# A change to a kernel

A Trainium2 kernel in Tile for eight cores. Each change is traced through the code before it is run; then its result is given, and at the end why.

## The inputs

From the reference program:

~~~python
kernel_name = 'mk_xattn_seq_d1_seqx_r2_4a6faf'
~~~

The reference program's inputs, by name, type and shape, before any split over the cores:

~~~text
x: bfloat16 [2, 2048, 512]
ctx_1024: bfloat16 [2, 77, 512]
L0_xattn_enc_in_w: bfloat16 [1536, 512]
L0_xattn_enc_in_b: bfloat16 [1536]
L0_xattn_enc_out_w: bfloat16 [512, 512]
L0_xattn_enc_out_b: bfloat16 [512]
L0_xattn_enc_ff1_w: bfloat16 [2048, 512]
L0_xattn_enc_ff1_b: bfloat16 [2048]
L0_xattn_enc_ff2_w: bfloat16 [512, 2048]
L0_xattn_enc_ff2_b: bfloat16 [512]
L0_xattn_enc_n1_s: bfloat16 [512]
L0_xattn_enc_n1_b: bfloat16 [512]
L0_xattn_enc_n2_s: bfloat16 [512]
L0_xattn_enc_n2_b: bfloat16 [512]
L0_xattn_enc_rel: bfloat16 [256, 16]
L0_xattn_dec_sa_in_w: bfloat16 [1536, 512]
L0_xattn_dec_sa_in_b: bfloat16 [1536]
L0_xattn_dec_sa_out_w: bfloat16 [512, 512]
L0_xattn_dec_sa_out_b: bfloat16 [512]
L0_xattn_dec_ca_in_w: bfloat16 [1536, 512]
L0_xattn_dec_ca_in_b: bfloat16 [1536]
L0_xattn_dec_ca_out_w: bfloat16 [512, 512]
L0_xattn_dec_ca_out_b: bfloat16 [512]
L0_xattn_dec_ff1_w: bfloat16 [2048, 512]
L0_xattn_dec_ff1_b: bfloat16 [2048]
L0_xattn_dec_ff2_w: bfloat16 [512, 2048]
L0_xattn_dec_ff2_b: bfloat16 [512]
L0_xattn_dec_n1_s: bfloat16 [512]
L0_xattn_dec_n1_b: bfloat16 [512]
L0_xattn_dec_n2_s: bfloat16 [512]
L0_xattn_dec_n2_b: bfloat16 [512]
L0_xattn_dec_n3_s: bfloat16 [512]
L0_xattn_dec_n3_b: bfloat16 [512]
L0_xattn_dec_rel_self: bfloat16 [256, 16]
L0_xattn_dec_rel_cross: bfloat16 [256, 16]
~~~

## The kernel

This version passes the check below.

~~~python
import concourse.bass as bass
import concourse.tile as tile
from concourse import mybir
from concourse.masks import make_identity
BF = mybir.dt.bfloat16
F32 = mybir.dt.float32
AF = mybir.ActivationFunctionType
ALU = mybir.AluOpType
GROUPS = [list(range(8))]
D, H, T, NCTX = 512, 16, 2048, 77
EPS = 1e-6
SCALE = 32.0 ** -0.5
PRE = "L0_xattn_"
def input_shard_spec():
    all8 = ("core_a", "core_b", "hbm")
    return {
        PRE + "enc_ff1_w": (all8, None),
        PRE + "enc_ff1_b": (all8,),
        PRE + "enc_ff2_w": (all8, None),
        PRE + "enc_ff2_b": (all8,),
        PRE + "enc_rel": (None, all8),
    }
def kernel(tc, ins, outs):
    with (
        tc.sbuf_pool(name="const", bufs=1) as cp,
        tc.sbuf_pool(name="work", bufs=2) as wp,
        tc.psum_pool(name="psum", bufs=1) as pp,
        tc.tile_pool(name="dram", bufs=1, space=bass.MemoryType.DRAM) as dp,
    ):
        _emit(tc, ins, outs, cp, wp, pp, dp)
def _emit(tc, ins, outs, cp, wp, pp, dp):
    nc = tc.nc
    W = {k[len(PRE):]: v for k, v in ins.items() if k.startswith(PRE)}
    x, ctx, out = ins["x"], ins["ctx_1024"], outs[0]
    mm, act, dve, pool = nc.tensor.matmul, nc.scalar, nc.vector, nc.gpsimd
    psp = nc.sync.partition_id()
    pga = nc.gpsimd.partition_id()
    def ct(name, shape, dt=BF):
        return cp.tile(shape, dt, name=name)
    def wt(name, shape, dt=BF, bufs=None):
        return wp.tile(shape, dt, name=name, tag=name, bufs=bufs)
    epg = tc.sbuf_pool(name="enc", bufs=1)
    ep = epg.__enter__()
    late = {}
    def et(name, shape, dt=BF, bufs=None, tag=None):
        return ep.tile(shape, dt, name=name, tag=tag or name, bufs=bufs)
    def qt(name, shape, dt=BF, bufs=1):
        return late["p"].tile(shape, dt, name=name, tag=name, bufs=bufs)
    def pm(name="m"):
        return pp.tile([128, 512], F32, name=name, tag="m", bufs=2)
    def pmb(name="mb"):
        return pp.tile([128, 1024], BF, name=name, tag="m", bufs=2)
    act.preload_act_table_set("natural_log_exp_and_others")
    ident = ct("ident", [128, 128])
    make_identity(nc, ident[:])
    anti = ct("anti", [128, 128])
    pool.memset(anti[:], 0.0)
    pool.affine_select(
        out=anti[:], in_=anti[:], compare_op=ALU.not_equal, fill=1.0, base=-127, pattern=[[1, 128]], channel_multiplier=1
    )
    ones = ct("ones", [128, 32])
    dve.memset(ones[:], 1.0)
    mhalf = ct("mhalf", [128, 8], F32)
    dve.memset(mhalf[:], -0.5)
    okc = ct("okc", [128, 9], F32)
    dve.memset(okc[:], 1.0)
    xs = []
    xflat = x[:, :, :].rearrange("b t d -> (b t) d")
    vraw = [ct(f"vraw{k}", [128, 128]) for k in range(2)]
    vTf = [ct(f"vTf{k}", [128, 128], F32) for k in range(2)]
    vTb = [ct(f"vTb{k}", [128, 128]) for k in range(2)]
    for k in range(2):
        dve.memset(vraw[k][:], 0.0)
    ncol = [0, 0]
    col = {}
    def vec(eng, name, src, n, k=1):
        c0 = ncol[k]
        ncol[k] += n
        col[name] = (k, c0)
        eng.dma_start(out=vraw[k][c0:c0 + n, 0:src.shape[-1]], in_=src)
    def rows(ap):
        return ap.rearrange("(c p) -> c p", p=128)
    def load_x(j):
        t = et("xs", [128, 4, D], BF, 3)
        xs.append(t)
        src = xflat[bass.ds((psp % 2) * T + 512 * j, 512), :].rearrange("(t p) d -> p t d", p=128)
        if j == 0:
            for t0 in range(0, 4, 2):
                nc.sync.dma_start(out=t[:, t0:t0 + 2, :], in_=src[:, t0:t0 + 2, :])
        else:
            nc.sync.dma_start(out=t[:], in_=src)
    relr = et("relr", [128, 2, 96])
    dve.memset(relr[:], 0.0)
    nc.sync.dma_start(
        out=relr[:, :, 32:36],
        in_=W["dec_rel_self"][:, :].rearrange("(u p) h -> p u h", p=128)[:, :, bass.ds((psp // 2) * 4, 4)],
    )
    nc.scalar.dma_start(out=relr[:, :, 0:2], in_=W["enc_rel"][:, :].rearrange("(u p) h -> p u h", p=128))
    nc.scalar.dma_start(out=relr[:, :, 64:80], in_=W["dec_rel_cross"][:, :].rearrange("(u p) h -> p u h", p=128))
    load_x(0)
    vec(nc.scalar, "n1s", rows(W["dec_n1_s"][:]), 4, 0)
    vec(nc.scalar, "n1b", rows(W["dec_n1_b"][:]), 4, 0)
    vec(nc.sync, "sab", W["dec_sa_in_b"][:].rearrange("(t r) -> t r", t=3)[:, bass.ds((psp // 2) * 128, 128)], 3, 0)
    wsn = et("wsn", [128, 3, D])
    nc.sync.dma_start(
        out=wsn[:],
        in_=W["dec_sa_in_w"][:, :].rearrange("(t r) d -> r t d", t=3)[bass.ds((psp // 2) * 128, 128)],
    )
    bvb = ct("bvb", [128, 128])
    nc.sync.dma_start(
        out=bvb[:], in_=W["dec_sa_in_b"][bass.ds((psp // 2) * 128 + 1024, 128)].partition_broadcast(128)
    )
    cx = et("cx", [NCTX, 2, D])
    wen = et("wen", [64, 3, D])
    ebv = et("ebv", [NCTX, 64])
    def loads2():
        load_x(1)
        nc.sync.dma_start(out=cx[:], in_=ctx[:, :, :].rearrange("b k d -> k b d"))
        nc.sync.dma_start(
            out=wen[:], in_=W["enc_in_w"][:, :].rearrange("(t r) d -> r t d", t=3)[bass.ds(psp * 64, 64)]
        )
        load_x(2)
        vec(nc.gpsimd, "eb", W["enc_in_b"][:].rearrange("(t r) -> t r", t=3)[:, bass.ds(pga * 64, 64)], 3)
        nc.gpsimd.dma_start(out=ebv[:], in_=W["enc_in_b"][bass.ds(pga * 64 + 1024, 64)].partition_broadcast(NCTX))
        for nm, src in (
            ("en1s", "enc_n1_s"), ("en1b", "enc_n1_b"), ("en2s", "enc_n2_s"), ("en2b", "enc_n2_b"),
            ("n2s", "dec_n2_s"), ("n2b", "dec_n2_b"), ("n3s", "dec_n3_s"), ("n3b", "dec_n3_b"),
        ):
            vec(nc.gpsimd, nm, rows(W[src][:]), 4)
        vec(nc.gpsimd, "ef1b", rows(W["enc_ff1_b"][:]), 2)
        vec(nc.gpsimd, "ef2b", W["enc_ff2_b"][:].unsqueeze(0), 1)
        vec(nc.gpsimd, "cab", rows(W["dec_ca_in_b"][:]), 12)
        vec(nc.gpsimd, "f1b", rows(W["dec_ff1_b"][:]), 16)
    def bcast(name, src, n=128, mk=ct):
        t = mk(name, [n, D])
        nc.gpsimd.dma_start(out=t[:], in_=src.partition_broadcast(n))
        return t
    def tr_load(name, src, mk=ct):
        r, c = src.shape
        t = mk(name, [128, c // 128, r])
        nc.sync.dma_start_transpose(out=t[:], in_=src)
        return t
    def vec_transpose(k):
        ps = pmb()
        nc.tensor.transpose(ps[:, 0:128], vraw[k][:], ident[:])
        dve.tensor_copy(vTf[k][:], ps[:, 0:128])
        dve.tensor_copy(vTb[k][:], ps[:, 0:128])
    def V(name, c=0, n=1):
        k, c0 = col[name]
        return vTf[k][:, c0 + c:c0 + c + n]
    def Vb(name, c=0, n=1):
        k, c0 = col[name]
        return vTb[k][:, c0 + c:c0 + c + n]
    def ln_stats(srcs, name, bufs=None, fast=False):
        n = len(srcs)
        p = srcs[0].shape[0]
        mv = wt(name + "mv", [128, n, 2], F32, bufs)
        for i, s in enumerate(srcs):
            st = wt(name + "st", [128, 6], F32, bufs)
            dve.bn_stats(out=st[0:p, :], in_=s)
            dve.bn_aggr(out=mv[0:p, i, :], in_=st[0:p, :])
        rs = wt(name + "rs", [128, n], F32, bufs)
        ve = wt(name + "ve", [128, n], F32, bufs)
        dve.tensor_scalar(ve[0:p, :], mv[0:p, :, 1], EPS, None, ALU.add)
        if fast:
            act.activation(ve[0:p, :], ve[0:p, :], AF.Ln)
            act.activation(rs[0:p, :], ve[0:p, :], AF.Exp, scale=-0.5)
        else:
            pool.tensor_tensor(rs[0:p, :], ve[0:p, :], mhalf[0:p, 0:n], ALU.pow)
        return mv, rs
    def ln_apply(dst, src, mv, rs, i):
        p = src.shape[0]
        dve.tensor_scalar(dst, src, mv[0:p, i, 0:1], rs[0:p, i:i + 1], ALU.subtract, ALU.mult)
    wsr = et("wsr", [128, 4, 384])
    wsf = ct("wsf", [128, 4, 384])
    sbias = ct("sbias", [128, 2], F32)
    svb = ct("svb", [128, 128], F32)
    def self_weights():
        vec_transpose(0)
        for c in range(4):
            ps = pmb()
            for t in range(3):
                nc.tensor.transpose(ps[:, t * 128:(t + 1) * 128], wsn[:, t, c * 128:(c + 1) * 128], ident[:])
            act.activation(wsr[:, c, :], ps[:, 0:384], AF.Copy)
            dve.tensor_scalar(wsf[:, c, :], wsr[:, c, :], V("n1s", c), None, ALU.mult)
        for t in range(2):
            ps = pm()
            for c in range(4):
                mm(ps[:, 0:1], lhsT=wsr[:, c, t * 128:(t + 1) * 128], rhs=Vb("n1b", c), start=c == 0, stop=c == 3)
            dve.tensor_scalar(sbias[:, t:t + 1], ps[:, 0:1], V("sab", t), None, ALU.add)
        n1bb = et("n1bb", [128, 4, 128])
        dve.tensor_copy(n1bb[:], Vb("n1b", 0, 4).unsqueeze(2).to_broadcast([128, 4, 128]))
        ps = pm()
        for c in range(4):
            mm(ps[:, 0:128], lhsT=n1bb[:, c, :], rhs=wsr[:, c, 256:384], start=c == 0, stop=c == 3)
        dve.tensor_tensor(svb[:], ps[:, 0:128], bvb[:], ALU.add)
    qT = ct("qT", [128, T])
    kT = ct("kT", [128, T])
    vS = ct("vS", [128, 16, 128])
    def qkv(j):
        first = j == 0
        src = [xs[j][:, t, :] for t in range(4)]
        xn = et("xn", [128, 4, D], BF, 2)
        for t2 in range(2):
            mv, rs = ln_stats(src[2 * t2:2 * t2 + 2], "ln1", fast=first)
            for t in range(2):
                ln_apply(xn[:, 2 * t2 + t, :], src[2 * t2 + t], mv, rs, t)
            yield
        if first:
            self_weights()
        xT = et("xT", [128, 4, 512], BF, 2)
        for cc in range(2):
            ps = pmb()
            for c2 in range(2):
                c = 2 * cc + c2
                for t in range(4):
                    nc.tensor.transpose(
                        ps[:, c2 * 512 + t * 128:c2 * 512 + (t + 1) * 128], xn[:, t, c * 128:(c + 1) * 128], ident[:]
                    )
            if first:
                act.activation(xT[:, 2 * cc:2 * cc + 2, :], ps[:].rearrange("p (a b) -> p a b", a=2), AF.Copy)
            else:
                dve.tensor_copy(xT[:, 2 * cc:2 * cc + 2, :], ps[:].rearrange("p (a b) -> p a b", a=2))
            yield
        for t, dst in ((1, kT), (0, qT)):
            ps = pm()
            for c in range(4):
                mm(ps[:], lhsT=wsf[:, c, t * 128:(t + 1) * 128], rhs=xT[:, c, :], start=c == 0, stop=c == 3)
            if first and t == 0:
                act.activation(dst[:, 512 * j:512 * (j + 1)], ps[:], AF.Identity, bias=sbias[:, t:t + 1])
            else:
                dve.tensor_scalar(dst[:, 512 * j:512 * (j + 1)], ps[:], sbias[:, t:t + 1], None, ALU.add)
            yield
        ps = pm()
        for t in range(4):
            for c in range(4):
                mm(
                    ps[:, t * 128:(t + 1) * 128], lhsT=xT[:, c, t * 128:(t + 1) * 128], rhs=wsf[:, c, 256:384],
                    start=c == 0, stop=c == 3,
                )
        dve.tensor_tensor(
            vS[:, 4 * j:4 * j + 4, :], ps[:].rearrange("p (a b) -> p a b", a=4),
            svb[:].unsqueeze(1).to_broadcast([128, 4, 128]), ALU.add,
        )
        yield
    LU, LS = 608, 384
    uD = dp.tile([96, LU], BF, name="uD")
    sD = dp.tile([32, LS], BF, name="sD")
    Tself = ct("Tself", [128, 4, 256])
    Tenc = ct("Tenc", [NCTX, 2, NCTX])
    Tcr = ct("Tcr", [NCTX, H, 64])
    def flip(dst, src):
        p, n = src.shape
        ps = pm()
        mm(ps[0:p, 0:n], lhsT=anti[0:p, 128 - p:128], rhs=src, start=True, stop=True)
        dve.tensor_copy(dst, ps[0:p, 0:n])
    def rel_tables():
        ps = pmb()
        for u in range(2):
            nc.tensor.transpose(ps[0:96, u * 128:(u + 1) * 128], relr[:, u, :], ident[:])
        emb = et("emb", [96, 256], F32)
        dve.tensor_copy(emb[:], ps[0:96, 0:256])
        nf = ct("nf", [96, 1], F32)
        dve.tensor_scalar(nf[:], emb[:, 127:128], -1.0, None, ALU.mult)
        ex = et("ex", [96, 256], BF)
        act.activation(ex[:], emb[:], AF.Exp, bias=nf[:, 0:1])
        U = et("U", [96, LU])
        dve.memset(U[:], 1.0)
        rg = et("rg", [96, 256], F32)
        rh = et("rh", [96, 256], F32)
        dve.tensor_scalar(rg[:], emb[:], nf[:, 0:1], 35.0, ALU.add, ALU.is_le)
        dve.tensor_scalar(rh[:], emb[:], nf[:, 0:1], -35.0, ALU.add, ALU.is_ge)
        dve.tensor_tensor(rg[:], rg[:], rh[:], ALU.mult)
        dve.tensor_reduce(okc[0:96, 8:9], rg[:], axis=mybir.AxisListType.X, op=ALU.min)
        ssb = et("ssb", [32, LS])
        dve.memset(ssb[:], 0.0)
        dve.memset(ssb[:, 254:LS], 1.0)
        dve.tensor_copy(ssb[:, 127:128], ex[32:64, 128:129])
        dve.tensor_copy(ssb[:, 128:255], ex[32:64, 1:128])
        nc.sync.dma_start(out=sD[:], in_=ssb[:])
        a = sD[:]
        fs = et("fs", [128, 4, 256], BF, tag="fx")
        nc.sync.dma_start(out=fs[:], in_=bass.AP(a.tensor, a.offset, [[1, 128], [LS, 4], [1, 256]]))
        for hp in range(2):
            flip(Tself[:, 2 * hp:2 * hp + 2, :].rearrange("p a b -> p (a b)"), fs[:, 2 * hp:2 * hp + 2, :].rearrange("p a b -> p (a b)"))
        e = ex[64:96, 128:205]
        rev = bass.AP(e.tensor, e.offset + 76, [list(e.ap[0]), [-1, 77]])
        dve.tensor_copy(U[64:96, 0:77], rev)
        dve.tensor_copy(U[64:96, 77:204], ex[64:96, 1:128])
        e = emb[0:32, 1:77]
        rev = bass.AP(e.tensor, e.offset + 75, [list(e.ap[0]), [-1, 76]])
        dve.tensor_copy(U[0:32, 0:76], rev)
        dve.tensor_copy(U[0:32, 76:153], emb[0:32, 128:205])
        nc.sync.dma_start(out=uD[:], in_=U[:])
        a = uD[:]
        fe = et("fe", [NCTX, 2, NCTX], BF)
        nc.sync.dma_start(out=fe[:], in_=bass.AP(a.tensor, a.offset, [[1, NCTX], [LU, 2], [1, NCTX]]))
        flip(Tenc[:].rearrange("p a b -> p (a b)"), fe[:].rearrange("p a b -> p (a b)"))
        fc = et("fc", [NCTX, H, 64], BF, tag="fx")
        nc.sync.dma_start(out=fc[:], in_=bass.AP(a.tensor, a.offset + 64 * LU + psp * 64, [[1, NCTX], [LU, H], [1, 64]]))
        for hp in range(2):
            flip(Tcr[:, 8 * hp:8 * hp + 8, :].rearrange("p a b -> p (a b)"), fc[:, 8 * hp:8 * hp + 8, :].rearrange("p a b -> p (a b)"))
    a2a = [ct(f"a2a{j}", [128, 8, 64]) for j in range(4)]
    def check_d(ld, p, n, c):
        t = wt("ck", [128, 512], F32, 1)
        dve.tensor_scalar(t[0:p, 0:n], ld, -28.0, None, ALU.is_ge)
        dve.scalar_tensor_tensor(
            out=t[0:p, 0:n], in0=ld, scalar=44.0, in1=t[0:p, 0:n], op0=ALU.is_le, op1=ALU.mult
        )
        dve.tensor_reduce(okc[0:p, c:c + 1], t[0:p, 0:n], axis=mybir.AxisListType.X, op=ALU.min)
    def att_scores(j, i):
        qs = 128 * max(i - 4 * j, 0)
        r = i - 4 * j
        P2 = []
        for pr in range(2):
            S = pp.tile([128, 2, 512], F32, name="S", tag="S", bufs=2)
            for hh in range(2):
                h = 2 * pr + hh
                mm(
                    S[:, hh, qs:512], lhsT=kT[32 * h:32 * h + 32, i * 128:(i + 1) * 128],
                    rhs=qT[32 * h:32 * h + 32, 512 * j + qs:512 * (j + 1)], start=True, stop=True,
                    tile_position=(32 * h, 0),
                )
            P = wt("P", [128, 2, 512], BF, 6)
            act.activation(P[:, :, qs:512], S[:, :, qs:512], AF.Exp, scale=SCALE)
            if r >= -1:
                t0, n = (128, 128) if r < 0 else (0, min(256, 512 - qs))
                dve.tensor_tensor(
                    P[:, :, qs:qs + n], P[:, :, qs:qs + n], Tself[:, 2 * pr:2 * pr + 2, t0:t0 + n], ALU.mult
                )
            P2.append(P)
        return P2
    acc = {}
    def att_values(j, i, P2):
        qs = 128 * max(i - 4 * j, 0)
        last = 4 * j + 3
        if i == 0:
            acc["O"] = pp.tile([128, 512], F32, name="O", tag="O")
            acc["D"] = pp.tile([128, 512], F32, name="Dn", tag="Dn")
        O, Dn = acc["O"], acc["D"]
        for h in range(4):
            mm(
                O[32 * h:32 * h + 32, qs:512], lhsT=vS[:, i, 32 * h:32 * h + 32], rhs=P2[h // 2][:, h % 2, qs:512],
                start=i == 0, stop=i == last, tile_position=(0, 32 * h),
            )
        for h in range(4):
            mm(
                Dn[32 * h:32 * h + 32, qs:512], lhsT=ones[:], rhs=P2[h // 2][:, h % 2, qs:512],
                start=i == 0, stop=i == last, tile_position=(0, 32 * h),
            )
        if i == last:
            on = wt("on", [128, 8, 64])
            normalize(on[:].rearrange("p a b -> p (a b)"), O[:], Dn[:], 128, 512, j)
            exchange(a2a[j][:], on[:], rearrange="R p S f -> S p R f")
    def normalize(dst, o, d, p, n, c):
        ld = wt("ld", [128, 512], F32, 1)
        act.activation(ld[0:p, 0:n], d, AF.Ln)
        rr = wt("rr", [128, 512], F32)
        act.activation(rr[0:p, 0:n], ld[0:p, 0:n], AF.Exp, scale=-1.0)
        dve.tensor_tensor(dst, o, rr[0:p, 0:n], ALU.mult)
        check_d(ld[0:p, 0:n], p, n, c)
    def exchange(dst, src, **kw):
        with tc.collective(replica_groups=GROUPS, shared_outs=[dst], sems=1) as cc:
            (recv,) = cc.sems
            inc = cc.remote_dma_broadcast_einops(dst, src, remote_sem=recv, **kw)
            cc.wait_inc(recv, inc, acquire=[dst])
    NB = 2 * NCTX
    kcT = ct("kcT", [128, 4, 2, NCTX])
    vc = ct("vc", [NCTX, 2, D])
    def affine_T(src_bf, sname, bname, dst):
        for cc in range(2):
            ps = pmb()
            for c2 in range(2):
                for b in range(2):
                    o0 = c2 * 512 + b * NCTX
                    c = 2 * cc + c2
                    tgt = ps[:, c2 * 512 + b * 78:c2 * 512 + b * 78 + NCTX]
                    nc.tensor.transpose(tgt, src_bf[:, b, c * 128:(c + 1) * 128], ident[0:NCTX, 0:NCTX])
            for c2 in range(2):
                c = 2 * cc + c2
                sv = ps[:, c2 * 512:c2 * 512 + 156].rearrange("p (b k) -> p b k", b=2)[:, :, 0:NCTX]
                dv = dst[:, c, :].rearrange("p (b k) -> p b k", b=2)
                if sname is None:
                    dve.tensor_copy(dv, sv)
                else:
                    dve.tensor_scalar(dv, sv, V(sname, c), V(bname, c), ALU.mult, ALU.add)
    def encoder():
        mv, rs = ln_stats([cx[:, b, :] for b in range(2)], "eln")
        cn = et("cn", [NCTX, 2, D], BF, 2, "c2")
        for b in range(2):
            ln_apply(cn[:, b, :], cx[:, b, :], mv, rs, b)
        cT = et("cT", [128, 4, NB], BF)
        affine_T(cn, "en1s", "en1b", cT)
        yield
        weT = et("weT", [128, 4, 192])
        for cc in range(2):
            ps = pmb()
            for c2 in range(2):
                for t in range(3):
                    c = 2 * cc + c2
                    nc.tensor.transpose(
                        ps[:, c2 * 192 + t * 64:c2 * 192 + (t + 1) * 64], wen[:, t, c * 128:(c + 1) * 128], ident[0:64, 0:64]
                    )
            dve.tensor_copy(weT[:, 2 * cc:2 * cc + 2, :], ps[:, 0:384].rearrange("p (a b) -> p a b", a=2))
        yield
        qk = []
        for t in range(2):
            ps = pm()
            for c in range(4):
                mm(ps[0:64, 0:NB], lhsT=weT[:, c, t * 64:(t + 1) * 64], rhs=cT[:, c, :], start=c == 0, stop=c == 3)
            dst = et(f"eqk{t}", [64, NB], BF)
            dve.tensor_scalar(dst[:], ps[0:64, 0:NB], V("eb", t)[0:64], None, ALU.add)
            qk.append(dst)
        ve = et("evs", [NCTX, 2, 64], BF)
        ps = pm()
        for b in range(2):
            for c in range(4):
                mm(
                    ps[0:NCTX, b * 64:(b + 1) * 64], lhsT=cT[:, c, b * NCTX:(b + 1) * NCTX], rhs=weT[:, c, 128:192],
                    start=c == 0, stop=c == 3,
                )
        dve.tensor_tensor(
            ve[:], ps[0:NCTX, 0:128].rearrange("p (b d) -> p b d", b=2),
            ebv[:].unsqueeze(1).to_broadcast([NCTX, 2, 64]), ALU.add,
        )
        yield
        sE = et("sE", [NCTX, 2, 2, NCTX], F32)
        for h in range(2):
            ps = pm()
            for b in range(2):
                mm(
                    ps[0:NCTX, b * NCTX:(b + 1) * NCTX], lhsT=qk[0][32 * h:32 * h + 32, b * NCTX:(b + 1) * NCTX],
                    rhs=qk[1][32 * h:32 * h + 32, b * NCTX:(b + 1) * NCTX], start=True, stop=True, tile_position=(32 * h, 0),
                )
            dve.scalar_tensor_tensor(
                out=sE[:, h, :, :], in0=ps[0:NCTX, 0:NB].rearrange("p (b k) -> p b k", b=2), scalar=SCALE,
                in1=Tenc[:, h, :].unsqueeze(1).to_broadcast([NCTX, 2, NCTX]), op0=ALU.mult, op1=ALU.add,
            )
        s4 = sE[:].rearrange("p h b k -> p (h b) k")
        mx = et("mx", [NCTX, 4], F32)
        dve.tensor_reduce(mx[:], s4, axis=mybir.AxisListType.X, op=ALU.max)
        dve.tensor_tensor(s4, s4, mx[:].unsqueeze(2).to_broadcast([NCTX, 4, NCTX]), ALU.subtract)
        act.activation(s4, s4, AF.Exp)
        dve.tensor_reduce(mx[:], s4, axis=mybir.AxisListType.X, op=ALU.add)
        dve.reciprocal(mx[:], mx[:])
        Pn = et("Pn", [NCTX, 4, NCTX])
        dve.tensor_tensor(Pn[:], s4, mx[:].unsqueeze(2).to_broadcast([NCTX, 4, NCTX]), ALU.mult)
        ps = pmb()
        for i in range(4):
            nc.tensor.transpose(ps[0:NCTX, i * 78:i * 78 + NCTX], Pn[:, i, :], ident[0:NCTX, 0:NCTX])
        Pe = et("Pe", [NCTX, 4, NCTX], BF)
        dve.tensor_copy(Pe[:], ps[0:NCTX, 0:312].rearrange("p (i k) -> p i k", i=4)[:, :, 0:NCTX])
        O = pm()
        for h in range(2):
            for b in range(2):
                mm(
                    O[32 * h:32 * h + 32, b * NCTX:(b + 1) * NCTX], lhsT=ve[:, b, 32 * h:32 * h + 32],
                    rhs=Pe[:, 2 * h + b, :], start=True, stop=True, tile_position=(0, 32 * h),
                )
        eo = et("eo", [64, NB], BF)
        dve.tensor_copy(eo[:], O[0:64, 0:NB])
        yield
        g1 = et("g1", [64, 8, NB], tag="g")
        exchange(g1[:], eo[:], repeat="R p f -> S p R f")
        yield
        eT = et("eT", [128, 4, NB], BF)
        g1v = g1[:].rearrange("p (c u) f -> p c u f", u=2)
        for u in range(2):
            dve.tensor_copy(eT[64 * u:64 * u + 64, :, :], g1v[:, :, u, :])
        yield
        x1 = et("x1", [NCTX, 2, D], F32, 3, "xs")
        for b in range(2):
            ps = pm()
            for c in range(4):
                mm(ps[0:NCTX, :], lhsT=eT[:, c, b * NCTX:(b + 1) * NCTX], rhs=weo[:, c, :], start=c == 0, stop=c == 3)
            cb = et(f"cb{b}", [NCTX, D], F32, 2, "c2")
            pool.tensor_tensor(cb[:], cx[:, b, :], beo[:], ALU.add)
            dve.tensor_tensor(x1[:, b, :], ps[0:NCTX, :], cb[:], ALU.add)
        yield
        mv, rs = ln_stats([x1[:, b, :] for b in range(2)], "eln2")
        cn2 = et("cn2", [NCTX, 2, D], BF, 2, "c2")
        x1b = et("x1b", [NCTX, 2, D], BF, 2, "c2")
        for b in range(2):
            ln_apply(cn2[:, b, :], x1[:, b, :], mv, rs, b)
            pool.tensor_copy(x1b[:, b, :], x1[:, b, :])
        cT2 = et("cT2", [128, 4, NB], BF)
        affine_T(cn2, "en2s", "en2b", cT2)
        yield
        hT = et("ehT", [128, 2, NB], BF)
        for m in range(2):
            ps = pm()
            for c in range(4):
                mm(ps[:, 0:NB], lhsT=we1[:, c, m * 128:(m + 1) * 128], rhs=cT2[:, c, :], start=c == 0, stop=c == 3)
            dve.tensor_scalar(hT[:, m, :], ps[:, 0:NB], V("ef1b", m), 0.0, ALU.add, ALU.max)
        g2 = et("g2", [128, 8, 2 * NB])
        exchange(g2[:], hT[:].rearrange("p a b -> p (a b)"), repeat="R p f -> S p R f")
        yield
        g2v = g2[:].rearrange("p r (m f) -> p (r m) f", m=2)
        x1T = et("x1T", [128, 4, NB], BF)
        affine_T(x1b, None, None, x1T)
        ps = pm()
        for c in range(16):
            mm(ps[0:64, 0:NB], lhsT=we2[:, c, :], rhs=g2v[:, c, :], start=c == 0, stop=c == 15)
        yield
        ef = et("ef", [64, NB], BF)
        dve.tensor_scalar(ef[:], ps[0:64, 0:NB], V("ef2b")[0:64], None, ALU.add)
        g3 = et("g3", [64, 8, NB], tag="g")
        exchange(g3[:], ef[:], repeat="R p f -> S p R f")
        yield
        fT = et("fT", [128, 4, NB], BF)
        mT = et("mT", [128, 4, NB], BF)
        g3v = g3[:].rearrange("p (c u) f -> p c u f", u=2)
        for u in range(2):
            dve.tensor_copy(fT[64 * u:64 * u + 64, :, :], g3v[:, :, u, :])
        dve.tensor_tensor(mT[:], fT[:], x1T[:], ALU.add)
        yield
        for oc in range(4):
            ps = pm()
            for c in range(4):
                mm(ps[:, 0:NB], lhsT=wckv[:, c, oc * 128:(oc + 1) * 128], rhs=mT[:, c, :], start=c == 0, stop=c == 3)
            dve.tensor_scalar(
                kcT[:, oc, :, :].rearrange("p b k -> p (b k)"), ps[:, 0:NB], V("cab", 4 + oc), None, ALU.add
            )
        yield
        for b in range(2):
            ps = pm()
            for c in range(4):
                mm(
                    ps[0:NCTX, :], lhsT=mT[:, c, b * NCTX:(b + 1) * NCTX], rhs=wckv[:, c, 512:1024], start=c == 0, stop=c == 3
                )
            dve.tensor_tensor(vc[:, b, :], ps[0:NCTX, :], bcv[:], ALU.add)
    qcb = ct("qcb", [128, 4], F32)
    f1b = ct("f1b", [128, 16], F32)
    def fold_weights():
        ps = pm()
        for oc in range(4):
            for c in range(4):
                mm(ps[:, oc:oc + 1], lhsT=wcq[:, c, oc * 128:(oc + 1) * 128], rhs=Vb("n2b", c), start=c == 0, stop=c == 3)
        dve.tensor_tensor(qcb[:], ps[:, 0:4], V("cab", 0, 4), ALU.add)
        ps = pm()
        for oc in range(16):
            for c in range(4):
                mm(ps[:, oc:oc + 1], lhsT=w1[:, c, oc * 128:(oc + 1) * 128], rhs=Vb("n3b", c), start=c == 0, stop=c == 3)
        dve.tensor_tensor(f1b[:], ps[:, 0:16], V("f1b", 0, 16), ALU.add)
        for c in range(4):
            dve.tensor_scalar(wcq[:, c, :], wcq[:, c, :], V("n2s", c), None, ALU.mult)
        for c in range(4):
            dve.tensor_scalar(w1[:, c, :], w1[:, c, :], V("n3s", c), None, ALU.mult)
    def ln_T(y, name, fast):
        mv, rs = ln_stats([y], name, fast=fast)
        yn = wt(name + "n", [128, D])
        ln_apply(yn[:], y, mv, rs, 0)
        ps = pmb()
        for c in range(4):
            nc.tensor.transpose(ps[:, c * 128:(c + 1) * 128], yn[:, c * 128:(c + 1) * 128], ident[:])
        yT = wt(name + "T", [128, 4, 128])
        dve.tensor_copy(yT[:].rearrange("p a b -> p (a b)"), ps[:, 0:512])
        return yT
    def post(j):
        def pm(tag=None):
            if j < 3:
                return pp.tile([128, 512], F32, name="m", tag="m", bufs=2)
            if tag:
                return pp.tile([128, 512], F32, name=tag, tag=tag)
            return pp.tile([128, 2, 512], F32, name="S", tag="S", bufs=2)[:, 0, :]
        xr = qt("xr", [128, D], BF, 2)
        for b in range(2):
            nc.sync.dma_start(out=xr[64 * b:64 * b + 64, :], in_=x[b][bass.ds(psp * 64 + 512 * j, 64), :])
        xb = qt("xb", [128, D], F32)
        pool.tensor_tensor(xb[:], xr[:], bso[:], ALU.add)
        ps = pm()
        av = a2a[j][:].rearrange("p (g b) q -> p g (b q)", b=2)
        for g in range(4):
            mm(ps[:], lhsT=av[:, g, :], rhs=wso[:, g, :], start=g == 0, stop=g == 3)
        y1 = qt("y1", [128, D], F32)
        dve.tensor_tensor(y1[:], ps[:], xb[:], ALU.add)
        y1b = qt("y1b", [128, D], F32)
        pool.tensor_tensor(y1b[:], y1[:], bco[:], ALU.add)
        yield
        yT = ln_T(y1[:], "ln2", j == 3)
        yield
        ps = pm()
        for oc in range(4):
            for c in range(4):
                mm(
                    ps[:, oc * 128:(oc + 1) * 128], lhsT=wcq[:, c, oc * 128:(oc + 1) * 128], rhs=yT[:, c, :],
                    start=c == 0, stop=c == 3,
                )
        qc = qt("qc", [128, 4, 128])
        dve.tensor_tensor(
            qc[:], ps[:].rearrange("p (a b) -> p a b", a=4), qcb[:].unsqueeze(2).to_broadcast([128, 4, 128]), ALU.add
        )
        yield
        Pc = qt("Pc", [NCTX, 4, 4, 2, 64])
        for rg in range(4):
            ps = pm()
            sl = slice(32 * rg, 32 * rg + 32)
            for oc in range(4):
                for b in range(2):
                    o0 = oc * 128 + b * 64
                    mm(
                        ps[0:NCTX, o0:o0 + 64], lhsT=kcT[sl, oc, b, :], rhs=qc[sl, oc, b * 64:(b + 1) * 64],
                        start=True, stop=True, tile_position=(32 * rg, 0),
                    )
            act.activation(Pc[:, rg].rearrange("p a b c -> p (a b c)"), ps[0:NCTX, :], AF.Exp, scale=SCALE)
            if j == 0:
                tv = Tcr[:].rearrange("p (o r) q -> p o r q", r=4)[:, :, rg, :]
                for b in range(2):
                    dve.tensor_tensor(Pc[:, rg, :, b, :], Pc[:, rg, :, b, :], tv, ALU.mult)
            yield
        O, Dn = pm("O"), pm("Dn")
        for oc in range(4):
            for b in range(2):
                for rg in range(4):
                    h = oc * 4 + rg
                    o0 = oc * 128 + b * 64
                    mm(
                        O[32 * rg:32 * rg + 32, o0:o0 + 64], lhsT=vc[:, b, 32 * h:32 * h + 32], rhs=Pc[:, rg, oc, b, :],
                        start=True, stop=True, tile_position=(0, 32 * rg),
                    )
        for rg in range(4):
            mm(
                Dn[32 * rg:32 * rg + 32, :], lhsT=ones[0:NCTX, :], rhs=Pc[:, rg].rearrange("p a b c -> p (a b c)"),
                start=True, stop=True, tile_position=(0, 32 * rg),
            )
        oT = qt("oT", [128, 4, 128])
        normalize(oT[:].rearrange("p a b -> p (a b)"), O[:], Dn[:], 128, 512, 4 + j)
        yield
        ps = pm()
        for c in range(4):
            mm(ps[:], lhsT=oT[:, c, :], rhs=wco[:, c, :], start=c == 0, stop=c == 3)
        y2 = qt("y2", [128, D], F32)
        dve.tensor_tensor(y2[:], ps[:], y1b[:], ALU.add)
        y2b = qt("y2b", [128, D], F32)
        pool.tensor_tensor(y2b[:], y2[:], bf2[:], ALU.add)
        yield
        yT = ln_T(y2[:], "ln3", j == 3)
        yield
        hT = qt("hT", [128, 16, 128])
        for m4 in range(4):
            ps = pm()
            for m1 in range(4):
                m = 4 * m4 + m1
                for c in range(4):
                    mm(
                        ps[:, m1 * 128:(m1 + 1) * 128], lhsT=w1[:, c, m * 128:(m + 1) * 128], rhs=yT[:, c, :],
                        start=c == 0, stop=c == 3,
                    )
            for m1 in range(4):
                m = 4 * m4 + m1
                pv = ps[:, m1 * 128:(m1 + 1) * 128]
                if j == 3 and m4 % 2 == 0:
                    act.activation(hT[:, m, :], pv, AF.Relu, bias=f1b[:, m:m + 1])
                else:
                    dve.tensor_scalar(hT[:, m, :], pv, f1b[:, m:m + 1], 0.0, ALU.add, ALU.max)
            yield
        ps = pm()
        for m in range(16):
            mm(ps[:], lhsT=hT[:, m, :], rhs=w2[:, m, :], start=m == 0, stop=m == 15)
        yield
        yo = qt("yo", [128, D], BF, 2)
        dve.tensor_tensor(yo[:], ps[:], y2b[:], ALU.add)
        og = qt("og", [128, 8, D], BF, 2)
        exchange(og[:], yo[:], repeat="R p f -> S p R f")
        for b in range(2):
            nc.sync.dma_start(
                out=out[b][512 * j:512 * (j + 1), :].rearrange("(r i) d -> i r d", i=64), in_=og[64 * b:64 * b + 64, :, :]
            )
    def adv(g, n=1):
        for _ in range(n):
            next(g, None)
    def rest(g):
        for _ in g:
            pass
    blocks = [(j, i) for j in range(4) for i in range(4 * j + 4)]
    state = {}
    def att_step(n, fill):
        j, i = blocks[n]
        P2 = state.pop(n) if n in state else att_scores(j, i)
        if n + 1 < len(blocks) and (blocks[n + 1][0] == j or n + 1 in (12, 24)):
            state[n + 1] = att_scores(*blocks[n + 1])
        fill()
        att_values(j, i, P2)
    q1, q2, q3, en = qkv(1), qkv(2), qkv(3), encoder()
    rel_tables()
    rest(qkv(0))
    loads2()
    weo = tr_load("weo", W["enc_out_w"][:, :], et)
    we1 = tr_load("we1", W["enc_ff1_w"][:, :], et)
    we2 = tr_load("we2", W["enc_ff2_w"][:, :], et)
    beo = bcast("beo", W["enc_out_b"][:], NCTX, et)
    bso = bcast("bso", W["dec_sa_out_b"][:])
    bcv = bcast("bcv", W["dec_ca_in_b"][1024:1536], NCTX)
    bco = bcast("bco", W["dec_ca_out_b"][:])
    bf2 = bcast("bf2", W["dec_ff2_b"][:])
    wckv = tr_load("wckv", W["dec_ca_in_w"][512:1536, :])
    load_x(3)
    wso = tr_load("wso", W["dec_sa_out_w"][:, :])
    wcq = tr_load("wcq", W["dec_ca_in_w"][0:512, :])
    wco = tr_load("wco", W["dec_ca_out_w"][:, :])
    w1 = tr_load("w1", W["dec_ff1_w"][:, :])
    w2 = tr_load("w2", W["dec_ff2_w"][:, :])
    for n in range(0, 4):
        att_step(n, lambda: adv(q1, 2))
    rest(q1)
    vec_transpose(1)
    def f1():
        adv(q2)
        adv(en)
    for n in range(4, 12):
        att_step(n, f1)
    rest(q2)
    def f2():
        adv(q3)
        adv(en)
    for n in range(12, 20):
        att_step(n, f2)
    rest(q3)
    rest(en)
    fold_weights()
    epg.__exit__(None, None, None)
    with tc.sbuf_pool(name="late", bufs=1) as late["p"]:
        p0, p1, p2, p3 = post(0), post(1), post(2), post(3)
        def f3():
            adv(p0, 2)
        def f4():
            adv(p1, 1)
        for n in range(20, 28):
            att_step(n, f3)
        rest(p0)
        for n in range(28, 40):
            att_step(n, f4)
        rest(p1)
        done = object()
        while True:
            a = next(p2, done)
            b = next(p3, done)
            if a is done and b is done:
                break
~~~

## The check

Each version is built for the chip and then run in the instruction-level simulator with its race detector on. The run must end, and the outputs must be finite and agree with the reference within bounds. A version can fail by a data race, a semaphore race, a deadlock, NaN or inf, wrong values, a read of memory that it has not written, or a refusal by the build. The simulator fills memory that was never written with NaN and refuses most reads of bytes that still belong to an earlier tile. Tile gives a tile its slot at its first write; tiles of one tag take their slots in the order in which the code first writes them, while other ready work may be reordered; a deadlock over slots is found when the kernel is built.

## Change 1, to the kernel above

~~~diff
--- before.py
+++ after.py
@@ -27,7 +27,8 @@
         tc.psum_pool(name="psum", bufs=1) as pp,
         tc.tile_pool(name="dram", bufs=1, space=bass.MemoryType.DRAM) as dp,
     ):
-        _emit(tc, ins, outs, cp, wp, pp, dp)
+        with tc.manual_schedule():
+            _emit(tc, ins, outs, cp, wp, pp, dp)
 def _emit(tc, ins, outs, cp, wp, pp, dp):
     nc = tc.nc
     W = {k[len(PRE):]: v for k, v in ins.items() if k.startswith(PRE)}
@@ -44,13 +45,12 @@
     late = {}
     def et(name, shape, dt=BF, bufs=None, tag=None):
         return ep.tile(shape, dt, name=name, tag=tag or name, bufs=bufs)
-    def qt(name, shape, dt=BF, bufs=1):
+    def qt(name, shape, dt=BF, bufs=2):
         return late["p"].tile(shape, dt, name=name, tag=name, bufs=bufs)
     def pm(name="m"):
         return pp.tile([128, 512], F32, name=name, tag="m", bufs=2)
     def pmb(name="mb"):
         return pp.tile([128, 1024], BF, name=name, tag="m", bufs=2)
-    act.preload_act_table_set("natural_log_exp_and_others")
     ident = ct("ident", [128, 128])
     make_identity(nc, ident[:])
     anti = ct("anti", [128, 128])
@@ -62,8 +62,10 @@
     dve.memset(ones[:], 1.0)
     mhalf = ct("mhalf", [128, 8], F32)
     dve.memset(mhalf[:], -0.5)
-    okc = ct("okc", [128, 9], F32)
-    dve.memset(okc[:], 1.0)
+    smr = ct("smr", [128, 9], F32)
+    sml = ct("sml", [128, 16], F32)
+    dve.memset(smr[:], 0.0)
+    dve.memset(sml[:], 0.0)
     xs = []
     xflat = x[:, :, :].rearrange("b t d -> (b t) d")
     vraw = [ct(f"vraw{k}", [128, 128]) for k in range(2)]
@@ -91,15 +93,16 @@
             nc.sync.dma_start(out=t[:], in_=src)
     relr = et("relr", [128, 2, 96])
     dve.memset(relr[:], 0.0)
+    nc.scalar.dma_start(out=relr[:, :, 0:2], in_=W["enc_rel"][:, :].rearrange("(u p) h -> p u h", p=128))
+    nc.scalar.dma_start(out=relr[:, :, 64:80], in_=W["dec_rel_cross"][:, :].rearrange("(u p) h -> p u h", p=128))
     nc.sync.dma_start(
         out=relr[:, :, 32:36],
         in_=W["dec_rel_self"][:, :].rearrange("(u p) h -> p u h", p=128)[:, :, bass.ds((psp // 2) * 4, 4)],
     )
-    nc.scalar.dma_start(out=relr[:, :, 0:2], in_=W["enc_rel"][:, :].rearrange("(u p) h -> p u h", p=128))
-    nc.scalar.dma_start(out=relr[:, :, 64:80], in_=W["dec_rel_cross"][:, :].rearrange("(u p) h -> p u h", p=128))
     load_x(0)
     vec(nc.scalar, "n1s", rows(W["dec_n1_s"][:]), 4, 0)
     vec(nc.scalar, "n1b", rows(W["dec_n1_b"][:]), 4, 0)
+    act.preload_act_table_set("natural_log_exp_and_others")
     vec(nc.sync, "sab", W["dec_sa_in_b"][:].rearrange("(t r) -> t r", t=3)[:, bass.ds((psp // 2) * 128, 128)], 3, 0)
     wsn = et("wsn", [128, 3, D])
     nc.sync.dma_start(
@@ -254,35 +257,29 @@
         ps = pm()
         mm(ps[0:p, 0:n], lhsT=anti[0:p, 128 - p:128], rhs=src, start=True, stop=True)
         dve.tensor_copy(dst, ps[0:p, 0:n])
+    U = et("U", [96, LU])
+    ssb = et("ssb", [32, LS])
+    dve.memset(ssb[:, 0:127], 0.0)
+    dve.memset(ssb[:, 255:LS], 1.0)
+    dve.memset(U[:], 1.0)
+    fs = et("fs", [128, 4, 256], BF)
+    fe = et("fe", [NCTX, 2, NCTX], BF)
+    fc = et("fc", [NCTX, H, 64], BF)
+    emb = et("emb", [96, 256], F32)
+    nf = ct("nf", [96, 1], F32)
     def rel_tables():
         ps = pmb()
         for u in range(2):
             nc.tensor.transpose(ps[0:96, u * 128:(u + 1) * 128], relr[:, u, :], ident[:])
-        emb = et("emb", [96, 256], F32)
         dve.tensor_copy(emb[:], ps[0:96, 0:256])
-        nf = ct("nf", [96, 1], F32)
         dve.tensor_scalar(nf[:], emb[:, 127:128], -1.0, None, ALU.mult)
         ex = et("ex", [96, 256], BF)
         act.activation(ex[:], emb[:], AF.Exp, bias=nf[:, 0:1])
-        U = et("U", [96, LU])
-        dve.memset(U[:], 1.0)
-        rg = et("rg", [96, 256], F32)
-        rh = et("rh", [96, 256], F32)
-        dve.tensor_scalar(rg[:], emb[:], nf[:, 0:1], 35.0, ALU.add, ALU.is_le)
-        dve.tensor_scalar(rh[:], emb[:], nf[:, 0:1], -35.0, ALU.add, ALU.is_ge)
-        dve.tensor_tensor(rg[:], rg[:], rh[:], ALU.mult)
-        dve.tensor_reduce(okc[0:96, 8:9], rg[:], axis=mybir.AxisListType.X, op=ALU.min)
-        ssb = et("ssb", [32, LS])
-        dve.memset(ssb[:], 0.0)
-        dve.memset(ssb[:, 254:LS], 1.0)
         dve.tensor_copy(ssb[:, 127:128], ex[32:64, 128:129])
         dve.tensor_copy(ssb[:, 128:255], ex[32:64, 1:128])
-        nc.sync.dma_start(out=sD[:], in_=ssb[:])
+        nc.scalar.dma_start(out=sD[:], in_=ssb[:])
         a = sD[:]
-        fs = et("fs", [128, 4, 256], BF, tag="fx")
-        nc.sync.dma_start(out=fs[:], in_=bass.AP(a.tensor, a.offset, [[1, 128], [LS, 4], [1, 256]]))
-        for hp in range(2):
-            flip(Tself[:, 2 * hp:2 * hp + 2, :].rearrange("p a b -> p (a b)"), fs[:, 2 * hp:2 * hp + 2, :].rearrange("p a b -> p (a b)"))
+        nc.scalar.dma_start(out=fs[:], in_=bass.AP(a.tensor, a.offset, [[1, 128], [LS, 4], [1, 256]]))
         e = ex[64:96, 128:205]
         rev = bass.AP(e.tensor, e.offset + 76, [list(e.ap[0]), [-1, 77]])
         dve.tensor_copy(U[64:96, 0:77], rev)
@@ -291,23 +288,26 @@
         rev = bass.AP(e.tensor, e.offset + 75, [list(e.ap[0]), [-1, 76]])
         dve.tensor_copy(U[0:32, 0:76], rev)
         dve.tensor_copy(U[0:32, 76:153], emb[0:32, 128:205])
+    def self_flip():
+        for hp in range(2):
+            flip(Tself[:, 2 * hp:2 * hp + 2, :].rearrange("p a b -> p (a b)"), fs[:, 2 * hp:2 * hp + 2, :].rearrange("p a b -> p (a b)"))
+    def other_dmas():
         nc.sync.dma_start(out=uD[:], in_=U[:])
         a = uD[:]
-        fe = et("fe", [NCTX, 2, NCTX], BF)
         nc.sync.dma_start(out=fe[:], in_=bass.AP(a.tensor, a.offset, [[1, NCTX], [LU, 2], [1, NCTX]]))
+        nc.sync.dma_start(out=fc[:], in_=bass.AP(a.tensor, a.offset + 64 * LU + psp * 64, [[1, NCTX], [LU, H], [1, 64]]))
+    def other_flips():
         flip(Tenc[:].rearrange("p a b -> p (a b)"), fe[:].rearrange("p a b -> p (a b)"))
-        fc = et("fc", [NCTX, H, 64], BF, tag="fx")
-        nc.sync.dma_start(out=fc[:], in_=bass.AP(a.tensor, a.offset + 64 * LU + psp * 64, [[1, NCTX], [LU, H], [1, 64]]))
         for hp in range(2):
             flip(Tcr[:, 8 * hp:8 * hp + 8, :].rearrange("p a b -> p (a b)"), fc[:, 8 * hp:8 * hp + 8, :].rearrange("p a b -> p (a b)"))
+        rg = et("rg", [96, 256], F32)
+        rh = et("rh", [96, 256], F32)
+        dve.tensor_scalar(rg[:], emb[:], nf[:, 0:1], -35.0, ALU.add, ALU.max)
+        dve.tensor_scalar(rh[:], emb[:], nf[:, 0:1], 35.0, ALU.add, ALU.min)
+        dve.tensor_tensor(rg[:], rg[:], rh[:], ALU.not_equal)
+        dve.tensor_reduce(smr[0:96, 8:9], rg[:], axis=mybir.AxisListType.X, op=ALU.max)
+        dve.tensor_scalar(smr[0:96, 8:9], smr[0:96, 8:9], 1e30, None, ALU.mult)
     a2a = [ct(f"a2a{j}", [128, 8, 64]) for j in range(4)]
-    def check_d(ld, p, n, c):
-        t = wt("ck", [128, 512], F32, 1)
-        dve.tensor_scalar(t[0:p, 0:n], ld, -28.0, None, ALU.is_ge)
-        dve.scalar_tensor_tensor(
-            out=t[0:p, 0:n], in0=ld, scalar=44.0, in1=t[0:p, 0:n], op0=ALU.is_le, op1=ALU.mult
-        )
-        dve.tensor_reduce(okc[0:p, c:c + 1], t[0:p, 0:n], axis=mybir.AxisListType.X, op=ALU.min)
     def att_scores(j, i):
         qs = 128 * max(i - 4 * j, 0)
         r = i - 4 * j
@@ -354,11 +354,10 @@
             exchange(a2a[j][:], on[:], rearrange="R p S f -> S p R f")
     def normalize(dst, o, d, p, n, c):
         ld = wt("ld", [128, 512], F32, 1)
-        act.activation(ld[0:p, 0:n], d, AF.Ln)
+        act.activation(ld[0:p, 0:n], d, AF.Ln, accum_out=sml[0:p, c:c + 1])
         rr = wt("rr", [128, 512], F32)
-        act.activation(rr[0:p, 0:n], ld[0:p, 0:n], AF.Exp, scale=-1.0)
+        act.activation(rr[0:p, 0:n], ld[0:p, 0:n], AF.Exp, scale=-1.0, accum_out=smr[0:p, c:c + 1])
         dve.tensor_tensor(dst, o, rr[0:p, 0:n], ALU.mult)
-        check_d(ld[0:p, 0:n], p, n, c)
     def exchange(dst, src, **kw):
         with tc.collective(replica_groups=GROUPS, shared_outs=[dst], sems=1) as cc:
             (recv,) = cc.sems
@@ -546,8 +545,9 @@
             dve.tensor_scalar(wcq[:, c, :], wcq[:, c, :], V("n2s", c), None, ALU.mult)
         for c in range(4):
             dve.tensor_scalar(w1[:, c, :], w1[:, c, :], V("n3s", c), None, ALU.mult)
-    def ln_T(y, name, fast):
+    def ln_T(y, name, fast, c):
         mv, rs = ln_stats([y], name, fast=fast)
+        pool.tensor_copy(sml[:, c:c + 1], mv[:, 0, 1:2])
         yn = wt(name + "n", [128, D])
         ln_apply(yn[:], y, mv, rs, 0)
         ps = pmb()
@@ -577,7 +577,7 @@
         y1b = qt("y1b", [128, D], F32)
         pool.tensor_tensor(y1b[:], y1[:], bco[:], ALU.add)
         yield
-        yT = ln_T(y1[:], "ln2", j == 3)
+        yT = ln_T(y1[:], "ln2", j >= 2, 8 + j)
         yield
         ps = pm()
         for oc in range(4):
@@ -592,21 +592,25 @@
         )
         yield
         Pc = qt("Pc", [NCTX, 4, 4, 2, 64])
-        for rg in range(4):
-            ps = pm()
-            sl = slice(32 * rg, 32 * rg + 32)
+        for rp in range(2):
+            pss = [pm(), pm()]
             for oc in range(4):
                 for b in range(2):
                     o0 = oc * 128 + b * 64
-                    mm(
-                        ps[0:NCTX, o0:o0 + 64], lhsT=kcT[sl, oc, b, :], rhs=qc[sl, oc, b * 64:(b + 1) * 64],
-                        start=True, stop=True, tile_position=(32 * rg, 0),
-                    )
-            act.activation(Pc[:, rg].rearrange("p a b c -> p (a b c)"), ps[0:NCTX, :], AF.Exp, scale=SCALE)
-            if j == 0:
-                tv = Tcr[:].rearrange("p (o r) q -> p o r q", r=4)[:, :, rg, :]
-                for b in range(2):
-                    dve.tensor_tensor(Pc[:, rg, :, b, :], Pc[:, rg, :, b, :], tv, ALU.mult)
+                    for r2 in range(2):
+                        rg = 2 * rp + r2
+                        sl = slice(32 * rg, 32 * rg + 32)
+                        mm(
+                            pss[r2][0:NCTX, o0:o0 + 64], lhsT=kcT[sl, oc, b, :], rhs=qc[sl, oc, b * 64:(b + 1) * 64],
+                            start=True, stop=True, tile_position=(32 * rg, 0),
+                        )
+            for r2 in range(2):
+                rg = 2 * rp + r2
+                act.activation(Pc[:, rg].rearrange("p a b c -> p (a b c)"), pss[r2][0:NCTX, :], AF.Exp, scale=SCALE)
+                if j == 0:
+                    tv = Tcr[:].rearrange("p (o r) q -> p o r q", r=4)[:, :, rg, :]
+                    for b in range(2):
+                        dve.tensor_tensor(Pc[:, rg, :, b, :], Pc[:, rg, :, b, :], tv, ALU.mult)
             yield
         O, Dn = pm("O"), pm("Dn")
         for oc in range(4):
@@ -634,7 +638,7 @@
         y2b = qt("y2b", [128, D], F32)
         pool.tensor_tensor(y2b[:], y2[:], bf2[:], ALU.add)
         yield
-        yT = ln_T(y2[:], "ln3", j == 3)
+        yT = ln_T(y2[:], "ln3", j >= 2, 12 + j)
         yield
         hT = qt("hT", [128, 16, 128])
         for m4 in range(4):
@@ -682,28 +686,34 @@
         fill()
         att_values(j, i, P2)
     q1, q2, q3, en = qkv(1), qkv(2), qkv(3), encoder()
+    loads2()
     rel_tables()
-    rest(qkv(0))
-    loads2()
+    q0 = qkv(0)
+    adv(q0, 2)
+    rest(q0)
+    self_flip()
     weo = tr_load("weo", W["enc_out_w"][:, :], et)
     we1 = tr_load("we1", W["enc_ff1_w"][:, :], et)
     we2 = tr_load("we2", W["enc_ff2_w"][:, :], et)
+    other_dmas()
+    load_x(3)
+    wckv = tr_load("wckv", W["dec_ca_in_w"][512:1536, :])
+    wso = tr_load("wso", W["dec_sa_out_w"][:, :])
+    wcq = tr_load("wcq", W["dec_ca_in_w"][0:512, :])
+    wco = tr_load("wco", W["dec_ca_out_w"][:, :])
+    w1 = tr_load("w1", W["dec_ff1_w"][:, :])
+    w2 = tr_load("w2", W["dec_ff2_w"][:, :])
+    adv(q1, 3)
+    for n in range(0, 4):
+        att_step(n, lambda: adv(q1, 1))
+    rest(q1)
     beo = bcast("beo", W["enc_out_b"][:], NCTX, et)
     bso = bcast("bso", W["dec_sa_out_b"][:])
     bcv = bcast("bcv", W["dec_ca_in_b"][1024:1536], NCTX)
     bco = bcast("bco", W["dec_ca_out_b"][:])
     bf2 = bcast("bf2", W["dec_ff2_b"][:])
-    wckv = tr_load("wckv", W["dec_ca_in_w"][512:1536, :])
-    load_x(3)
-    wso = tr_load("wso", W["dec_sa_out_w"][:, :])
-    wcq = tr_load("wcq", W["dec_ca_in_w"][0:512, :])
-    wco = tr_load("wco", W["dec_ca_out_w"][:, :])
-    w1 = tr_load("w1", W["dec_ff1_w"][:, :])
-    w2 = tr_load("w2", W["dec_ff2_w"][:, :])
-    for n in range(0, 4):
-        att_step(n, lambda: adv(q1, 2))
-    rest(q1)
     vec_transpose(1)
+    other_flips()
     def f1():
         adv(q2)
         adv(en)
~~~

### Trace

1. Hunks in order.
- `_emit` goes inside `tc.manual_schedule()`.
- `qt` default bufs goes 1 to 2. The table preload moves behind six scalar-queue DMAs.
- `okc` becomes `smr` [128,9] and `sml` [128,16], both set to zero.
- The `relr` DMAs swap order.
- `U`, `ssb`, `fs`, `fe`, `fc`, `emb`, `nf` are hoisted. `fs` and `fc` lose tag "fx", and the `ssb` memsets narrow.
- The `sD` and `fs` DMAs move to the scalar queue. `rel_tables` splits into `self_flip`, `other_dmas` and `other_flips`, with a new range flag.
- `check_d` goes. `normalize` gains two `accum_out`. `ln_T` gains a pool copy into `sml`.
- Cross scores go two `rg` at a time, with `pss = [pm(), pm()]`. `fast` becomes `j >= 2`.
- Driver: `loads2()` comes first, the broadcasts follow q1, and q1 starts early.

2. Program order now matters: is anything read in the code before its writer? `Tself` is first read at n=0, after `self_flip()`. `Tenc` is read in encoder part 4, at n=7; `other_flips()` runs before n=4. `Tcr` is read in post(0), from n=20. `weo`, `we1`, `we2` are loaded before n=0. `beo` and `bcv` are loaded before n=4, and the encoder starts at n=4. `bso`, `bco`, `bf2` are read from n=20. vraw[1] is filled in `loads2()` and transposed after q1. Every read has a writer ahead of it.

3. Does `att_scores` run ahead of its `qkv`? q1 has 7 parts: three before n=0, four at n=0..3, then `rest`. Block 4 is (1,0), and its scores are not prefetched. Block 12 is (2,0), prefetched at n=11 before `fill()`. By then f1 ran at n=4..10, seven parts of q2, so kT, qT and vS for 1024:1536 are written. Block 24 is prefetched at n=23, after `rest(q3)` at n=20. Closed.

4. Can tag "xs" (3 slots) lock up? First writes run xs0, xs1, xs2, xs3, x1. `load_x(3)` needs xs0 free; q0 is complete earlier in the code. x1 needs xs1, read by q1, also complete. Nothing on the sync queue behind `load_x(3)` feeds q0. Tag "c2": cn, cb0, cb1, cn2, x1b; each reuse has its predecessor's readers earlier (cb0 and cb1 are read before `ln_stats` "eln2").

5. Can PSUM tag "m" (2 slots) lock up? The risky tile is the encoder `ps` of the 16-step matmul, held across a `yield`. Encoder part 10 runs at n=13 and part 11 at n=14. Between them comes one q3 part, the third, which takes one "m" tile and drains it at once. One held plus one used is two. In post(0) and post(1), the FFN `ps` is held across a yield with the same generator next. During p2/p3, p2 uses "m", while p3 uses "S", "O", "Dn". At n=28..39 p1 uses "m" and attention uses "S", "O", "Dn". No circular wait.

6. Does `pss = [pm(), pm()]` fit? For j<3 it takes both "m" slots. The earlier `qc` source tile is drained before its yield. rp=0 writes both, two Exp drain them, and rp=1 takes them again. For j=3 it takes both "S" slots, with `[:, 0, :]` of each, hence different banks. Row tiles 0 and 32 now alternate. The Trainium skill's PSUM page warns that different row tiles must not write one bank together; here each `r2` has its own bank. The rp=1 row tiles reuse those banks only after the Exp reads. Indices: rg = 0,1 then 2,3; `Pc[:, rg]` is covered fully, and `Tcr` is applied for every rg at j=0. Closed.

7. Do p2 and p3, interleaved in written order, need two of each late tile? Those that live across yields do: y1, y1b, y2, hT and so on, and `bufs=2` gives them. `ln2T` and `ln3T` have two by default, `og` and `yo` have two. `ld` has one but is drained inside one part. No third live tile appears. og of p2 and p3 wait on the output DMAs of p0 and p1, issued earlier in the code.

8. Space, in bytes rounded to 32. Const: large weights 32768+12288+8192, qT/kT/vS 12288, the rest about 22.7 KB, totalling 88224. Work: P 12288, on 2048, ld 2048, rr 4096, LN outputs 8192, small 1280, totalling 29952. Enc: xs through xT 41472; tables and flags 9984; encoder 14368+10880; weights 9216; totalling 85920. The sum is 204096, against about 208 KiB. "fs"/"fc" add 2048 and "ck" frees 2048. Late: singles 20480 doubled, plus xr and yo 4096, plus og 16384, is 61440, below enc. PSUM: 2+4+1+1 = 8 banks. Fits.

9. Is `ssb` fully written before the `sD` DMA? Columns 0:127 are zero, 127 and 128:255 come from `ex`, 255:384 are 1.0. Before, column 254 was set to 1.0 and then overwritten by `ex`, so the bytes agree. `U` is all ones before its copies. The `fs` read follows the `sD` write on one queue; the DMA page says same-queue DMAs are unordered without a semaphore, but both name `sD`, a Tile tile, so the dependency is tracked and waited on. `uD` is the same.

10. New operands. `accum_out` is an fp32 [p,1] SBUF column, and ScalarE has an accumulator output. Columns c = 0..7 fit both; `sml` 8+j and 12+j reach 15. The pool copy reads `mv` in SBUF, legal for GpSimd. The flag: inside ±35, max(v,-35) equals min(v,35), giving 0; outside, 1 times 1e30, finite. Neither tile feeds an output, as `okc` did not. ln2/ln3 at j=2 use Ln and Exp with scale -0.5, the same value as pow(-0.5), in the preloaded set.

11. Table preload order: no activation is issued before its new place; only DMAs precede it. Collectives: exchanges occur in one code order on all cores, g3 reuses g1 after the eT copies, and the transposing loads are all issued before the first exchange at n=3.

12. Weighing: nothing certain was found. The riskiest access is the interleaved cross-score write under written order, closed by `pss = [pm(), pm()]` with separate banks and by the `bufs=2` default for p2/p3. The rest depends on how `manual_schedule` treats slots and collectives, which is not printed. The forecast is that it passes.

Verdict before the run: it passes the check (chance of passing: 80 in 100).

### Result

The version passed the check.

## Why change 1 passed

A near version deadlocked:

~~~text
concourse.bass_interp.DeadlockException: Deadlock detected!
Tile y1_2385 (needed by I-2386, InstTensorTensor from kernel.py::576) is waiting for a slot of tag 'y1' (without tag= or offset=, a tile's tag is its name) of pool 'late' (bufs=1); all of that tag's slots are held by y1_2371.
If the tiles on a line above must be live at the same time, raise bufs= for their tag or give some of them another tag.
Core 0, ins I-2388, InstTensorTensor from kernel.py::578 deadlocked waiting for instruction I-2386, InstTensorTensor from kernel.py::576 to complete in instruction I-2388
[cut]
~~~

From that version to this one:

~~~diff
--- before.py
+++ after.py
@@ -46,5 +46,5 @@
     def et(name, shape, dt=BF, bufs=None, tag=None):
         return ep.tile(shape, dt, name=name, tag=tag or name, bufs=bufs)
-    def qt(name, shape, dt=BF, bufs=1):
+    def qt(name, shape, dt=BF, bufs=2):
         return late["p"].tile(shape, dt, name=name, tag=name, bufs=bufs)
     def pm(name="m"):
~~~

The place most likely to break was the closing loop, `a = next(p2, done)` then `b = next(p3, done)`, once `tc.manual_schedule()` wraps `_emit`. In one round p2 writes `y1` and `y1b`, then p3 writes its own `y1` and `y1b`. Only in the next round does p2 read its `y1` again, in `ln_T(y1[:], "ln2", j >= 2, 8 + j)`.

With `bufs=1`, p3's `y1` needs the slot that p2's still holds. That slot is freed by p2's LayerNorm reads, which stand later in the code. VectorE issues both the `y1` add and those reads, so in written order the add blocks the instructions that would release it. The near version's message shows this: `y1_2385` waits for tag `y1` of pool `late` (bufs=1), held by `y1_2371`. I-2388, the Pool add that makes `y1b`, waits behind I-2386. That `y1_2371` is p2's tile and `y1_2385` p3's is likely; the message does not name the generators.

`def qt(name, shape, dt=BF, bufs=2)` gives each of the two live generators a slot. The rule comes from the message together with the code's order. The kernel before the change had the same loop and `bufs=1`, but no manual schedule, so p2's ready reads could likely be placed before p3's write.

The trace in hindsight. The forecast was right. Step 7 decided it: p2 and p3 each need a slot for `y1`, and `bufs=2` gives it.

Step 1, "behind six scalar-queue DMAs": there are four, two into `relr` plus `n1s` and `n1b`. Step 5, "while p3 uses "S", "O", "Dn"": p3 also takes tag "m", because `ln_T` calls the outer `pmb()`; the lockstep rounds keep this harmless.

The byte totals of step 8 recount exactly. Step 12 ranked the cross-score writes as the riskiest access beside `bufs=2`, although the near version fails at the slots. It also left the treatment of slots under `manual_schedule` open, a guess about the builder; the pass settles that for this order. The chip was not run.

To carry over. When a kernel moves to a manual schedule, check every tag whose tiles are written by two interleaved generators. If, in the written order, one generator's tile is read again after the other's first write by the engine that issues that write, the tag needs a slot for each, even where one slot passed under free scheduling.
